# A change to a kernel

A Trainium2 kernel in Tile. Each change is traced through the code before it is run; then its result is given, and at the end why.

## The inputs

From the reference program:

~~~python
kernel_name = 'mk_gnn_preln_d1_gnn_r8_da88e5'
~~~

The reference program's inputs, by name, type and shape:

~~~text
x: float32 [12500, 128]
src: int32 [412500]
dst: int32 [412500]
edge_attr_64: float32 [412500, 64]
L0_gnn_Wn: float32 [128, 128]
L0_gnn_bn: float32 [128]
L0_gnn_Wq: float32 [128, 128]
L0_gnn_bq: float32 [128]
L0_gnn_Wk: float32 [128, 128]
L0_gnn_bk: float32 [128]
L0_gnn_Wv: float32 [128, 128]
L0_gnn_bv: float32 [128]
L0_gnn_We: float32 [64, 128]
L0_gnn_be: float32 [128]
L0_gnn_A1: float32 [384, 128]
L0_gnn_b1: float32 [128]
L0_gnn_A2: float32 [128, 8]
L0_gnn_b2: float32 [8]
L0_gnn_gamma: float32 [128]
L0_gnn_beta: float32 [128]
~~~

## The kernel

This version passes the check below. Parts that the changes do not touch are left out, as marked.

~~~python
from contextlib import ExitStack
from itertools import chain
import concourse.bass as bass
import concourse.tile as tile
from concourse import mybir
from concourse.bass import ds, ts
from concourse.masks import make_identity
from concourse._compat import with_exitstack
FP = mybir.dt.float32
BF = mybir.dt.bfloat16
F16 = mybir.dt.float16
I32 = mybir.dt.int32
U8 = mybir.dt.uint8
F8 = mybir.dt.float8e4
AF = mybir.ActivationFunctionType
ALU = mybir.AluOpType
AX = mybir.AxisListType
ET = mybir.EngineType
PSUM = bass.MemoryType.PSUM
DRAM = bass.MemoryType.DRAM
P = 128
D = 128
DE = 64
H = 8
EPS = 1e-5
SLOPE = 0.2
SUPER = 8
WIN = 42
QUAD = 4
UNIT = (2, 3, 4)
RING = 72
RROWS = 20
UNIT_TILES = 12
LANES = 8
QBLOCKS = 12
TABS = 3
OUT = 128
STR = 5
DIG = 10
PIECE = 100
ROW = 2 * D + 1
MARK = 2048.0
MAGIC = float(3 << 22)
NGRP = 4
AHEAD_GRP = 6
NB = 4
FIRST = 1
BEHIND = 3
AHEAD = 140
LEAD = 4
SURE = 3.75
CHUNKS = ((57, 4), (46, 4), (46, 4), (45, 4), (45, 4), (45, 4), (45, 4), (33, 3), (24, 2), (17, 2))
BECAUSE = "worked out within these bounds on the chip"
def _ceil(a, b):
    return -(-a // b)
def mixed(*jobs):
    jobs = [[g, max(n, 1), 0] for g, n in jobs]
    while jobs:
        job = min(jobs, key=lambda j: (j[2] + 0.5) / j[1])
        try:
            next(job[0])
            job[2] += 1
        except StopIteration:
            jobs.remove(job)
            continue
        yield
def interleave(*jobs):
    for _ in mixed(*jobs):
        pass
def some_steps(job, n):
    for _ in range(n):
        next(job, None)
        yield
class Later:
    def __init__(self):
        self.now = 0
        self.todo = {}
    def after(self, steps, job):
        self.todo.setdefault(self.now + steps, []).append(job)
    def step(self):
        self.now += 1
        for job in self.todo.pop(self.now, []):
            job()
    def rest(self):
        while self.todo:
            self.step()
            yield
@with_exitstack
def kernel_body(ctx: ExitStack, tc: tile.TileContext, n_edges, x, src, dst, ea, w_nv, w_qt, w_kt,
                    w_et, a1, a2, rows, cols, b2, out):
    nc = tc.nc
    NP = x.shape[0]
    NTN = NP // P
    NT = src.shape[1]
    NG = NT // SUPER
    NBIN = DIG * DIG
# ... lines 97 to 100 left out
    for i, (n, _) in enumerate(CHUNKS):
# ... lines 102 to 104 left out
    NC = len(chunks)
# ... lines 106 to 129 left out
    NU = max(units_in)
    def quads_of(ct, nb):
        apart = [(s * ct + a, s * ct + min(a + QUAD, ct)) for s in range(nb) for a in range(0, ct, QUAD)]
        whole = [(a, min(a + QUAD, nb * ct)) for a in range(0, nb * ct, QUAD)]
        return apart if len(apart) == len(whole) else whole
    units = []
    start = 0
    for c, (_, _, ct, _) in enumerate(chunks):
# ... lines 138 to 149 left out
    const = ctx.enter_context(tc.tile_pool(name="const", bufs=1))
    keep = ctx.enter_context(tc.tile_pool(name="keep", bufs=1))
    dram = ctx.enter_context(tc.tile_pool(name="dram", bufs=1, space=DRAM))
    hn_tab = dram.tile([NP, D], FP, name="hn_tab")
    q_tab = dram.tile([NP, 3 * D], BF, name="q_tab")
    kv_tab = dram.tile([NP, 6 * D], BF, name="kv_tab")
    off_d = dram.tile([NT, P], U8, name="off_d")
    pl_d = dram.tile([4 * most_tiles, P], U8, name="pl_d")
    qrow_d = dram.tile([P, NT], I32, name="qrow_d")
    flag_d = dram.tile([P, NT], FP, name="flag_d")
    tab = dram.tile([spare + 8 * STR * P, ROW], FP, name="tab")
    late = ctx.enter_context(tc.tile_pool(name="late", bufs=1))
# ... lines 162 to 165 left out
    def wait_for(ins, other, reason):
        tc.add_manual_dep(ins, other.name, mybir.DependencyInfo(mybir.DependencyClass.Sync, mybir.DependencyReason.DATA),
                          reason=reason)
    def clear_ends(c):
        size = chunks[c][2] * P
        k = size - from_slot[c]
        for b in range(NTN if k > 0 else 0):
            at = base_of[c] + (b + 1) * size
            i = nc.sync.dma_start(out=tab[at - k:at, :].rearrange("(p j) r -> p (j r)", j=2), in_=blank[0:k // 2, :])
            for other in chain(*sent[:c]):
                tc.declare_no_dep(i.ins, other, reason="edges of the chunks before take no slot that is zeroed")
            ends_of[c].append(i.ins)
            yield
    ident = const.tile([P, P], FP, name="ident")
    make_identity(nc, ident)
    ident_b = const.tile([P, P], BF, name="ident_b")
    nc.vector.tensor_copy(ident_b, ident)
    ones = const.tile([P, P], FP, name="ones")
    nc.vector.memset(ones, 1.0)
    scratch = ExitStack()
    once = scratch.enter_context(tc.tile_pool(name="once", bufs=1))
    first = once.tile([P, P], FP, name="first")
# ... lines 188 to 190 left out
    nc.vector.scalar_tensor_tensor(first, ident, MARK, first, op0=ALU.mult, op1=ALU.add)
    first_b = const.tile([P, P], F16, name="first_b")
    nc.vector.tensor_copy(first_b, first)
    rest_b = const.tile([P, P], F16, name="rest_b")
    nc.vector.tensor_sub(rest_b, ones, first)
    def iota(name, n, base, step, mult, kind=FP, p=P, pattern=None):
        i = once.tile([p, n], I32, name=name + "_i")
        nc.gpsimd.iota(i, pattern=pattern or [[step, n]], base=base, channel_multiplier=mult)
        f = const.tile([p, n], kind, name=name)
        nc.vector.tensor_copy(f, i)
        return f
    slot_of = [iota(f"slot_of{c}", ct, 0, 1, ct) for c, (_, _, ct, _) in enumerate(chunks)]
    filled = [late.tile([P, NTN], FP, name=f"filled{c}") for c in range(4)]
    carry = [late.tile([P, NTN], FP, name=f"carry{c}") for c in range(2)]
    hole = late.tile([P, 8], FP, name="hole")
    hole_i = late.tile([P, 8], I32, name="hole_i")
    zeros = late.tile([P, ROW], FP, name="zeros")
    nc.vector.memset(zeros, 0.0)
    shift_of = [late.tile([P, 1], FP, name=f"shift_of{c}") for c in range(2)]
    iota_f = iota("iota_f", P, 1, 1, 0)
    bins_f = iota("bins_f", NBIN, 0, 1, 0)
    bins_b = const.tile([P, NBIN, STR], BF, name="bins_b")
# ... lines 213 to 217 left out
    rows_in = const.tile([STR * DIG, DIG], FP, name="rows_in")
# ... lines 219 to 221 left out
    same = const.tile([STR * DIG, STR], FP, name="same")
    first_row = once.tile([STR * DIG, 1], FP, name="first_row")
# ... lines 224 to 226 left out
    third = const.tile([P, 1], FP, name="third")
# ... lines 228 to 232 left out
    a2_sb = const.tile([P, 32], FP, name="a2_sb")
    nc.vector.memset(a2_sb, 0.0)
    nc.scalar.dma_start(out=a2_sb[:, :H], in_=a2)
    b2_all = const.tile([P, H + 1], FP, name="b2_all")
# ... lines 237 to 240 left out
    w_ea = const.tile([P, 2, D], FP, name="w_ea")
    pools = [ctx.enter_context(tc.tile_pool(name="count", bufs=2)), ctx.enter_context(tc.tile_pool(name="plan", bufs=1)),
             ctx.enter_context(tc.tile_pool(name="ps_c", bufs=1, space=PSUM))]
    beside = []
    def pools_of(c):
        return beside if c == 1 else pools
    ps_t = ctx.enter_context(tc.tile_pool(name="ps_t", bufs=1, space=PSUM))
    t_bank = ps_t.tile([P, 512], FP, name="t_bank")
    with tc.tile_pool(name="bias_row", bufs=1) as bp:
        b2_row = bp.tile([1, 32], FP, name="b2_row")
# ... lines 251 to 257 left out
    beta3 = const.tile([3, D], BF, name="beta3")
# ... lines 259 to 261 left out
    place1 = keep.tile([P, NT], U8, name="place1")
    block = keep.tile([P, NT], U8, name="block")
    base_i = keep.tile([1, NG], I32, name="base_i")
    trips = keep.tile([1, NC + 1], I32, name="trips")
    left = keep.tile([P, 1], FP, name="left")
    nc.vector.memset(left, 0.0)
    t_end = n_edges // P
    live = keep.tile([P, NT - t_end + 1], FP, name="live")
    slots = {}
    bounds = {}
    def index(c):
        g0, n, _, _ = chunks[c]
        t0, m = g0 * SUPER, n * SUPER
        raw_src, raw_dst = (xp.tile([P, most_cols], I32, name=name)[:, :m] for name in ("raw_src", "raw_dst"))
# ... lines 276 to 278 left out
        whole, f, offset = (xp.tile([P, most_cols + STR], FP, name=name)[:, :m] for name in ("whole", "f", "offset"))
# ... lines 280 to 287 left out
        head = xp.tile([1, NG], FP, name="head")
# ... lines 289 to 296 left out
        nc.vector.scalar_tensor_tensor(raw_src, f, float(P), whole, op0=ALU.mult, op1=ALU.add)
        inside = xp.tile([P, most_cols + STR], FP, name="whole")[:, :m]
# ... lines 299 to 312 left out
        for k, at in enumerate(range(0, m, QUAD * P)):
# ... lines 314 to 318 left out
            off_t = xp.tile([P, QUAD, P], U8, name=f"off_t{k % 2}")
# ... lines 320 to 328 left out
    def index_steps(c):
        return 12 + 2 * _ceil(chunks[c][1] * SUPER, QUAD * P)
    def whole_run():
        if t_end < NT:
            e_i = xp.tile([P, NT - t_end], I32, name="e_i")
            nc.gpsimd.iota(e_i, pattern=[[P, NT - t_end]], base=t_end * P, channel_multiplier=1)
            nc.vector.tensor_scalar(live[:, :NT - t_end], e_i, float(n_edges), None, op0=ALU.is_lt)
        bound_i = xp.tile([1, NG], I32, name="bound_i")
        nc.gpsimd.iota(bound_i, pattern=[[AHEAD, NG]], base=FIRST * NB * P - BEHIND * AHEAD - WIN, channel_multiplier=0)
        bounds["all"] = xp.tile([1, NG], FP, name="bound")
        nc.vector.tensor_scalar(bounds["all"], bound_i, float(NP - WIN), None, op0=ALU.min)
# ... lines 340 to 342 left out
    def count(c):
        g0, n, _, _ = chunks[c]
        cp, ip, ps_c = pools_of(c)
        hist = ps_c.tile([P, 512], FP, name="run")
# ... lines 347 to 351 left out
        for p0 in range(first_tile, last_tile, piece):
            w = min(piece, last_tile - p0)
            deep = ip.tile([P, piece if c == 0 else NBIN * STR // 2], FP, name="f" if c == 0 else "deep")
# ... lines 355 to 357 left out
            hi = cp.tile([P, piece], BF, name="hi")
# ... lines 359 to 361 left out
            lo = ip.tile([P, piece], BF, name="lo")
# ... lines 363 to 366 left out
            for t0 in range(0, w, wide):
                groups = _ceil(min(wide, w - t0), STR)
                if c == 0:
                    both = [xp.tile([P, wide * DIG], F16, name=f"one{i}_{t0 // wide % 2}") for i in range(2)]
                else:
                    one = cp.tile([P, NBIN, STR], F16, name="one").rearrange("p a b -> p (a b)")
# ... lines 373 to 387 left out
        below[c] = so = pools_of(c)[1].tile([STR * DIG, STR + 1, DIG], FP, name="below")
# ... lines 389 to 394 left out
    def plan(c):
        ct = chunks[c][2]
        _, ip, ps_c = pools_of(c)
        bank = ps_c.tile([P, 512], FP, name="run")
        tens = ip.tile([P, NBIN * STR // 2], FP, name="deep")[:STR * DIG, 0:NBIN]
# ... lines 400 to 404 left out
        least = ip.tile([P, 2], FP, name="least")
# ... lines 406 to 437 left out
    def values(row, engine, high):
        return nc.values_load_multi_w_load_instructions(
            row, engines=[engine], min_val=0, max_val=high, skip_runtime_bounds_check_because=BECAUSE)[1]
    def place_slots(c):
        g0, n, ct, tiles = chunks[c]
# ... lines 443 to 445 left out
        slots[c] = [late.tile([P, batch], I32, name=f"slots{c % 2}_{k}") for k in range(_ceil(nt, batch))]
        flags = {}
        first_none = max(0, t_end - g0 * SUPER)
        run = ps_c.tile([P, 512], FP, name="run")
        strips = run[:, :STR * NBIN].rearrange("p (b s) -> p b s", s=STR)
        half = DIG // 2
        for a in range(0, DIG, half):
            tens = ip.tile([P, NBIN * STR // 2], FP, name="deep")[:STR * DIG, :]
# ... lines 454 to 465 left out
        def select(t0):
            m = min(STR, nt - t0)
            if t0 % batch == 0:
                w = min(batch, nt - t0)
                near[:] = [cp.tile([P, batch], BF, name="near")]
                nc.vector.tensor_copy(near[0][:, :w], block[:, g0 * SUPER + t0:g0 * SUPER + t0 + w])
            one = cp.tile([P, NBIN, STR], F16, name="one")
            nc.vector.tensor_tensor(
                one[:, :, :m], bins_b[:, :, :m],
                near[0][:, t0 % batch:t0 % batch + m].unsqueeze(1).to_broadcast([P, NBIN, m]), op=ALU.is_equal)
            ones_of[t0] = one[:, :, :m]
        def add(t0, matrix):
            o = ones_of[t0]
            nc.tensor.matmul(strips[:, :, :o.shape[2]], lhsT=matrix, rhs=o, start=False, stop=False, skip_group_check=True)
        to_put = []
        def put_flags():
            for t0, t1, rank in to_put:
                nc.sync.dma_start(out=flag_d[:, g0 * SUPER + t0:g0 * SUPER + t1], in_=rank[:, :t1 - t0])
            to_put.clear()
        def settle(t0, t1):
# ... lines 486 to 490 left out
            rank = cp.tile([P, 8 * STR], FP, name="rank")
# ... lines 492 to 494 left out
            to = cp.tile([P, 8 * STR], FP, name="to")
            if c < NC - 1:
                nxt = chunks[c + 1][2] * P
                far = cp.tile([P, 8 * STR], FP, name="far")
# ... lines 499 to 511 left out
            some = cp.tile([P, 1], FP, name="some")
# ... lines 513 to 516 left out
        for t0 in range(0, nt, STR):
# ... lines 518 to 523 left out
            if t0 == done:
                flags[t0] = cp.tile([P, batch], FP, name="num")
# ... lines 526 to 533 left out
    def ready(c):
        yield from count(c)
        yield from plan(c)
        yield from place_slots(c)
    def ready_steps(c):
        nt = chunks[c][1] * SUPER
        return _ceil(nt, (8 if c == 0 else 5) * STR) + 4 + 2 * _ceil(nt, STR)
    def ready_planned():
        return _ceil(chunks[0][1] * SUPER, 8 * STR) + 3
    def ready_enough():
        return ready_steps(0) - 2 * _ceil(chunks[0][1] * SUPER, STR) + 2 * 8 + 1
    def nodes():
        xts, hns, partss, rests, tpos, hTs, means, sqs, rs, mp = {}, {}, {}, {}, {}, {}, {}, {}, {}, {}
        size = {b: min(NB, NTN - b * NB) for b in range(_ceil(NTN, NB))}
        def load(b):
            n = size[b]
            xts[b] = np_.tile([P, NB, D], FP, name="xt")
            nc.sync.dma_start(out=xts[b][:, :n, :], in_=x_c[:, b * NB:b * NB + n, :])
        def centre(b):
            n, y = size[b], xts[b][:, :size[b], :]
            mean = np_.tile([P, NB], FP, name="mean_n")
            nc.vector.tensor_reduce(mean[:, :n], y, AX.X, ALU.add)
            nc.vector.tensor_scalar(mean[:, :n], mean[:, :n], 1.0 / D, None, op0=ALU.mult)
            nc.vector.tensor_sub(y, y, mean[:, :n].unsqueeze(2).to_broadcast([P, n, D]))
        def square(b):
            n = size[b]
            sqs[b] = np_.tile([P, NB, D], FP, name="sq_n")
            nc.scalar.activation(sqs[b][:, :n, :], xts[b][:, :n, :], AF.Square)
        def spread(b):
            n = size[b]
            var = np_.tile([P, NB], FP, name="var_n")
            nc.vector.tensor_reduce(var[:, :n], sqs.pop(b)[:, :n, :], AX.X, ALU.add)
            rs[b] = np_.tile([P, NB], FP, name="rstd_n")
            nc.vector.tensor_scalar(rs[b][:, :n], var[:, :n], 1.0 / D, EPS, op0=ALU.mult, op1=ALU.add)
        def root(b):
            nc.scalar.activation(rs[b][:, :size[b]], rs[b][:, :size[b]], AF.Sqrt)
        def scale(b):
            n, y = size[b], xts[b][:, :size[b], :]
            r = rs.pop(b)
            nc.vector.reciprocal(r[:, :n], r[:, :n])
            nc.vector.tensor_mul(y, y, r[:, :n].unsqueeze(2).to_broadcast([P, n, D]))
        def turn(b):
            tpos[b] = tps.tile([P, NB, P], FP, name="tp")
            xt = xts.pop(b)
            for j in range(size[b]):
                nc.tensor.transpose(tpos[b][:, j, :], xt[:, j, :], ident)
        def relu(b):
            n = size[b]
            hTs[b] = np_.tile([P, NB, P], FP, name="hT")
            nc.scalar.activation(hTs[b][:, :n, :], tpos.pop(b)[:, :n, :], AF.Relu)
            hns[b] = np_.tile([P, NB, D], FP, name="hn")
            partss[b] = np_.tile([P, NB, 3, 3 * D], BF, name="parts")
        def project(b, j):
            mp[b, j] = mps.tile([P, 4, D], FP, name="mp")
            flat = mp[b, j].rearrange("p a d -> p (a d)")
            nc.tensor.matmul(flat, lhsT=hTs[b][:, j, :], rhs=w_all.rearrange("p a d -> p (a d)"), start=True, stop=False,
                             skip_group_check=True)
            nc.tensor.matmul(flat, lhsT=once3, rhs=bias3, start=False, stop=True, skip_group_check=True)
        def keep_h(b, j):
            nc.scalar.activation(hns[b][:, j, :], mp[b, j][:, 0, :], AF.Copy)
        def upper(b, j):
            nc.scalar.activation(partss[b][:, j, 0, :], mp[b, j][:, 1:4, :].rearrange("p a d -> p (a d)"), AF.Copy)
        def lower(b, j):
            rests[b, j] = rest = np_.tile([P, 3 * D], FP, name="rest")
            nc.vector.tensor_sub(rest, mp.pop((b, j))[:, 1:4, :].rearrange("p a d -> p (a d)"), partss[b][:, j, 0, :])
        def middle(b, j):
            nc.scalar.activation(partss[b][:, j, 1, :], rests[b, j], AF.Copy)
        def lowest(b, j):
            nc.vector.tensor_sub(partss[b][:, j, 2, :], rests.pop((b, j)), partss[b][:, j, 1, :])
        def store(b):
            t0, n = b * NB, size[b]
            parts = partss.pop(b)[:, :n]
            for s in range(3):
                i = nc.sync.dma_start(out=kv_c[:, t0:t0 + n, ts(s, 2 * D)], in_=parts[:, :, s, D:])
                for other in win_loads:
                    tc.declare_no_dep(i.ins, other, reason="windows before lie in nodes that were done by then")
            nc.scalar.dma_start(out=hn_c[:, t0:t0 + n, :], in_=hns.pop(b)[:, :n, :])
            for s in range(3):
                nc.scalar.dma_start(out=q_c[:, t0:t0 + n, ts(s, D)], in_=parts[:, :, s, 0:D])
            stored[0] += n
        when = {}
        def at(t, order, job, *args):
            when.setdefault(t, []).append((order, len(when.get(t, ())), job, args))
# ... lines 617 to 638 left out
    acc = ctx.enter_context(tc.tile_pool(name="acc", bufs=1)).tile([P, NTN, D], FP, name="acc")
    most = late.tile([P, 1], FP, name="most")
    sums = late.tile([P, 1], FP, name="sums")
    less_of = [late.tile([P, NU], FP, name=f"less_of{c}") for c in range(2)]
    nothing = late.tile([P, 1], FP, name="nothing")
    nc.vector.memset(nothing, 1e30)
    sums_of = [late.tile([P, NU], FP, name=f"sums_of{c}") for c in range(2)]
    def sum_chunk(c, most_in):
# ... lines 647 to 650 left out
        if c > 0:
            fade = late.tile([P, 1], FP, name="fade_sums")
# ... lines 653 to 656 left out
        part = late.tile([P, 1], FP, name="part_sums")
# ... lines 658 to 660 left out
    def newest(top_of, old, new, pool):
        top = pool.tile([P, 1], FP, name="top")
        nc.vector.tensor_reduce(top, top_of, AX.X, ALU.max)
        nc.tensor.transpose(t_bank[0:1, 0:P], top, ident)
        top1 = pool.tile([1, 1], FP, name="top1")
        nc.vector.tensor_reduce(top1, t_bank[0:1, 0:P], AX.X, ALU.max)
        nc.tensor.matmul(t_bank[:, 0:1], lhsT=ones[0:1, :], rhs=top1, start=True, stop=True)
        shift = pool.tile([P, 2], FP, name="shift")
# ... lines 669 to 671 left out
        fade = pool.tile([P, 1], FP, name="fade")
        nc.scalar.activation(fade, shift[:, 1:2], AF.Exp, bias=shift[:, 0:1], scale=1.0)
        return fade, shift[:, 0:1]
    rring = ctx.enter_context(tc.tile_pool(name="pr", bufs=1)).tile([P, RROWS, ROW], FP, name="row")
    main = ctx.enter_context(ExitStack())
    p2 = main.enter_context(tc.tile_pool(name="p2", bufs=3))
    p1 = main.enter_context(tc.tile_pool(name="p1", bufs=2))
    ps_row = main.enter_context(tc.tile_pool(name="ps_row", bufs=2, space=PSUM))
    xp = setup.enter_context(tc.tile_pool(name="index", bufs=1))
# ... lines 681 to 683 left out
    np_ = setup.enter_context(tc.tile_pool(name="nodes", bufs=2))
    node_steps = nodes()
    for _ in range(15):
        next(node_steps)
    weights = setup.enter_context(tc.tile_pool(name="weights", bufs=1))
    blank = weights.tile([P, 2 * ROW], FP, name="blank")
    nc.vector.memset(blank, 0.0)
    w_all = weights.tile([P, 4, D], FP, name="w_all")
    bias_all = weights.tile([P, 4, D], FP, name="bias_all")
    bias3 = weights.tile([3, 4 * D], BF, name="bias3")
    once3 = weights.tile([3, P], BF, name="once3")
    nc.vector.memset(once3, 1.0)
    with tc.tile_pool(name="prep", bufs=1) as prep, tc.tile_pool(name="prep_ps", bufs=1, space=PSUM) as pps:
        row_bc = prep.tile([P, 3, D], FP, name="row_bc")
# ... lines 698 to 701 left out
        a1_sb = prep.tile([P, 3, D], FP, name="a1_sb")
        nc.sync.dma_start(out=a1_sb, in_=a1.rearrange("(s p) d -> p s d", p=P))
        wt = prep.tile([P, 3, D], FP, name="wt")
        for i, w in enumerate((w_qt, w_kt, w_et)):
            nc.sync.dma_start(out=wt[:, i, :], in_=w)
        col = prep.tile([P, 3], FP, name="col")
        nc.sync.dma_start(out=col, in_=cols)
        fold = pps.tile([P, 4, D], FP, name="fold")
# ... lines 710 to 714 left out
        colb = prep.tile([P, 3, P], FP, name="colb")
        for i in range(3):
            nc.vector.tensor_copy(colb[:, i, :], col[:, i:i + 1].to_broadcast([P, P]))
        bias_ps = pps.tile([P, D], FP, name="bias_ps")
# ... lines 719 to 724 left out
        mean = prep.tile([P, 4], FP, name="mean_w")
# ... lines 726 to 730 left out
        beta = prep.tile([1, D], FP, name="beta")
        beta_parts = prep.tile([1, 3, D], BF, name="beta_parts")
        nc.scalar.dma_start(out=beta, in_=rows[4:5, :])
        bias_parts = prep.tile([1, 3, 4 * D], BF, name="bias_parts")
# ... lines 735 to 745 left out
    tps = setup.enter_context(tc.tile_pool(name="t_ps", bufs=1, space=PSUM))
    mps = setup.enter_context(tc.tile_pool(name="m_ps", bufs=2, space=PSUM))
    beside += [setup.enter_context(tc.tile_pool(name="count1", bufs=2)), setup.enter_context(tc.tile_pool(name="plan1", bufs=1)),
               setup.enter_context(tc.tile_pool(name="ps_c1", bufs=1, space=PSUM))]
    def nodes_for(g):
        while stored[0] * P < min(NP, FIRST * NB * P + AHEAD * (g - BEHIND)):
            next(node_steps)
    def first_nodes():
        while stored[0] < FIRST * NB and next(node_steps, 0) is None:
            yield
    first_ready = ready(0)
    for _ in indexing:
# ... lines 758 to 761 left out
    interleave((some_steps(first_ready, rest), rest), (first_nodes_done, 24))
    def scatter(c, g, k, row):
        g0 = chunks[c][0]
        m = min(P, n_edges - (g * SUPER + k) * P)
        if m > 0:
            t = (g - g0) * SUPER + k
            assert c < 2 or loaded[0] >= first_unit[c - 1] - 1
            i = nc.gpsimd.indirect_dma_start(
                out=tab[:, :], out_offset=bass.IndirectOffsetOnAxis(ap=slots[c][t // (8 * STR)][:m, t % (8 * STR):t % (8 * STR) + 1], axis=0),
                in_=row[:m, :], in_offset=None)
            for other in [*(sent[c - 1] if c else ()), *sent[c]][1 - LANES:]:
                tc.declare_no_dep(i.ins, other, reason="every edge has a slot of its own")
            for other in loads_of[c - 1] if c else ():
                tc.declare_no_dep(i.ins, other, reason="the edges of a chunk go to its own part of the table and the next")
            for other in chain(*ends_of[c + 1:]):
                tc.declare_no_dep(i.ins, other, reason="edges of the chunks before take no slot that is zeroed")
            if t == 0:
                for other in loads_of[c - 2] if c > 1 else ():
                    wait_for(i.ins, other, "the next part of the table has been read")
                assert c == 0 or c >= TABS or from_slot[c] == chunks[c][2] * P or len(ends_of[c]) == NTN
                for other in ends_of[c] if c < TABS else ():
                    wait_for(i.ins, other, "zeros are written before edges")
            sent[c].append(i.ins)
    halves = SUPER // 2
    loaded = [-1]
    taken = [0]
    def next_bank(c):
        taken[0] += 1
        if c > 0 and taken[0] % 3 == 0:
            return t_bank
        return ps_row.tile([P, 512], FP, name="row_ps")
    def first_stage():
        chunk_of = [c for c, (_, n, _, _) in enumerate(chunks) for _ in range(n)]
        win_v = kv_tab.rearrange("n (s d) -> (n s) d", s=3)
        later = Later()
        got = {}
        state = {}
        def load(g):
            c = chunk_of[g]
            g0, n, _, _ = chunks[c]
            i = g - g0
            ea_g = p2.tile([P, halves * P], FP, name="ea_t")
            nc.sync.dma_start(out=ea_g, in_=ea[g])
            if i % 8 == 0:
                state["bases"] = values(base_i[0:1, g:g + min(8, g0 + n - g)], ET.SP, NP - WIN)
            kv = p2.tile([3 * WIN, 2 * D], BF, name="kv")
            nodes_for(g if c == 0 else NG)
            i = nc.sync.dma_start(out=kv, in_=win_v[ds(state["bases"][i % 8] * 3, 3 * WIN), :])
            win_loads.append(i.ins)
            offs = p2.tile([3 * WIN, SUPER * P], U8, name="offs")
            nc.sync.dma_start(out=offs, in_=off_d[g * SUPER:(g + 1) * SUPER, :].rearrange("t e -> (t e)").unsqueeze(0)
                              .to_broadcast([3 * WIN, SUPER * P]))
            got[g] = ea_g, kv, offs
        def select(g):
            ea_g, kv, offs = got[g]
            sel = p1.tile([3 * WIN, SUPER * P], F8, name="sel")
            for k in range(2):
                part = ts(k, halves * P)
                nc.vector.tensor_scalar(sel[:, part], offs[:, part], third[:3 * WIN, :], None, op0=ALU.is_equal, saturate=False)
            got[g] = ea_g, kv, sel
        def evict(g, k, bank):
            at = (g * halves + k) * 2 % RROWS
            row = rring[:, at:at + 2, :]
            if k % 2 == 0:
                nc.scalar.activation(rring[:, at:at + 4, 0:1].rearrange("p (k b) r -> p k (b r)", b=2),
                                     place1[:, g * SUPER:(g + 1) * SUPER].rearrange("p (b k) -> p k b", b=2)[:, k:k + 2, :],
                                     AF.Copy)
            nc.scalar.activation(row[:, :, 1:ROW], bank, AF.Copy)
            for b in range(2):
                scatter(chunk_of[g], g, b * halves + k, row[:, b, :])
        load(0)
        load(1)
        select(0)
        for g in range(NG):
            for k in range(halves):
                later.step()
                ea_g, kv, sel = got[g]
                bank = next_bank(chunk_of[g]).rearrange("p (b d) -> p b d", b=2)
                nc.tensor.matmul(bank[:, :, 0:D], lhsT=ea_g[:, ts(k, P)], rhs=w_ea, start=True, stop=False,
                                 skip_group_check=True)
                for b in range(2):
                    nc.tensor.matmul(bank[:, b, :], lhsT=sel[:, ts(b * halves + k, P)], rhs=kv, start=False, stop=True,
                                     skip_group_check=True)
                later.after(1, lambda g=g, k=k, bank=bank: evict(g, k, bank))
                if k == 0 and g + 2 < NG:
                    load(g + 2)
                if k == 1 and g + 1 < NG:
                    select(g + 1)
                while chunk_of[g] == 0 and node_at[0] * chunks[0][1] * halves < node_at[1] * (g * halves + k + 1):
                    next(node_steps, None)
                    node_at[0] += 1
                yield
        yield from later.rest()
    def second_stage():
        rows_of, qws, plss, state = {}, {}, {}, {}
        held = pb.tile([P, RING, ROW], FP, name="rows_of")
        held_q = pb.tile([P, QBLOCKS, 3 * D], BF, name="qw")
        state["s_ps"] = ps_s.tile([P, 512], FP, name="s_ps")
        nc.vector.memset(state["s_ps"], 0.0)
        def load(i):
            w = units[i]
            c, b, nb, ct, n = w["c"], w["b"], w["nb"], w["ct"], w["n"]
            assert len(sent[c]) == min((chunks[c][0] + chunks[c][1]) * SUPER, _ceil(n_edges, P)) - chunks[c][0] * SUPER
            loaded[0] = i
            rows_of[i] = held[:, place_of[i]:place_of[i] + n, :]
            at = base_of[c] + b * ct * P
            got = nc.sync.dma_start(out=rows_of[i].rearrange("p (u j) r -> p u j r", u=nb),
                                    in_=tab[at:at + nb * ct * P, :].rearrange("(u p j) r -> p u j r", p=P, u=nb))
            for other in sent[c + 1] if c + 1 < NC else ():
                tc.declare_no_dep(got.ins, other, reason="the edges of a chunk go to its own part of the table and the next")
            for other in chain(sent[c][-2 * LANES:], holes_of[c][-2 * LANES:]):
                wait_for(got.ins, other, "a block's edges are in the table before it is read")
            loads_of[c].append(got.ins)
        def load_q(i):
            b, nb = units[i]["b"], units[i]["nb"]
            qws[i] = held_q[:, q_place[i]:q_place[i] + nb, :]
            nc.sync.dma_start(out=qws[i], in_=q_tab.rearrange("(p t) d -> p t d", p=P)[:, b:b + nb, :])
        def places(i):
            n = units[i]["n"]
            state["turned", i] = bank = next_bank(units[i]["c"] + 1)
            nc.tensor.transpose(bank[:n, 0:P], rows_of[i][:, 0:n, 0:1].rearrange("p j r -> p (j r)"), ident)
        def put_places(i):
            n = units[i]["n"]
            plT = p3.tile([most_tiles, P], U8, name=f"plT{i % 2}")
            nc.scalar.activation(plT[:n, :], state.pop(("turned", i))[:n, 0:P], AF.Copy)
            at = i % 4 * most_tiles
            queue = nc.sync if units[i]["c"] == NC - 1 else nc.scalar
            queue.dma_start(out=pl_d[at:at + n, :], in_=plT[:n, :])
        def spread_places(i):
            n = units[i]["n"]
            plss[i] = p1.tile([P, most_tiles * P], U8, name="pls")
            at = i % 4 * most_tiles
            nc.sync.dma_start(out=plss[i][:, 0:n * P], in_=pl_d[at:at + n, :].rearrange("t e -> (t e)").unsqueeze(0)
                              .to_broadcast([P, n * P]))
        def select(i):
            n = units[i]["n"] * P
            size = QUAD * P if units[i]["c"] < NC - 1 else n
            sel = p1.tile([P, most_tiles * P], F8, name="sel_q")
            for a in range(0, n, size):
                b = min(a + size, n)
                nc.vector.tensor_scalar(sel[:, a:b], plss[i][:, a:b], part1, None, op0=ALU.is_equal, saturate=False)
            plss[i] = sel
        def turn(i, q):
            a, b = units[i]["quads"][q]
            ct = units[i]["ct"]
            h_ps = ps_h.tile([P, QUAD * P], FP, name="h_ps")
# ... lines 908 to 916 left out
        def steep(i, q):
            a, b = units[i]["quads"][q]
            m = b - a
            h_ps = state.pop((i, q))[:, 0:m * P]
            low = p3.tile([P, QUAD * P], FP, name="low")[:, 0:m * P]
            nc.scalar.activation(low, h_ps, AF.Copy, scale=SLOPE)
            nc.vector.tensor_max(rows_of[i][:, a:b, 1:D + 1],
                                 h_ps.rearrange("p (j e) -> p j e", j=m), low.rearrange("p (j e) -> p j e", j=m))
        def heads_of(i):
            n = units[i]["n"]
            for r in range(4):
                nc.tensor.matmul(state["s_ps"][32 * r:32 * (r + 1), 0:n * 32].rearrange("p (t e) -> p t e", t=n), lhsT=a2_sb,
                                 rhs=rows_of[i][:, 0:n, 1 + 32 * r:1 + 32 * (r + 1)], start=True, stop=True,
                                 skip_group_check=True)
        def by_slot(i):
            n = 32 * units[i]["n"]
            state["zt"] = p3.tile([P, most_tiles * 32], FP, name="zt")
            nc.vector.transpose(state["zt"][:, 0:n], state["s_ps"][:, 0:n])
        def scores(i):
            w = units[i]
            c, b, nb, ct, n = w["c"], w["b"], w["nb"], w["ct"], w["n"]
            none = ps.tile([P, most_tiles], FP, name="none")[:, 0:n]
            nc.vector.tensor_tensor(none.rearrange("p (u j) -> p u j", u=nb), slot_of[c].unsqueeze(1).to_broadcast([P, nb, ct]),
                                    filled[c % 4][:, b:b + nb].unsqueeze(2).to_broadcast([P, nb, ct]), op=ALU.is_ge)
            summed = ps.tile([P, most_tiles], FP, name="summed")[:, 0:n]
# ... lines 942 to 945 left out
            state["score", i] = score = ps.tile([P, most_tiles], FP, name="score")
            state["top"] = ps.tile([P, 1], FP, name="top_of")
            nc.vector.tensor_tensor_reduce(score[:, 0:n], summed, none, 1.0, -3e38, op0=ALU.add, op1=ALU.max,
                                           accum_out=state["top"])
        def spread_top(i):
            nc.tensor.matmul(state["s_ps"][:, 0:P], lhsT=state["top"].to_broadcast([P, P]), rhs=ident, is_transpose=True,
                             start=True, stop=True, skip_group_check=True)
        def before(i):
            return less_of[units[i - 1]["c"] % 2][:, units[i - 1]["u"]:units[i - 1]["u"] + 1] if i > 0 else nothing
        def greatest(i):
            c, u = units[i]["c"], units[i]["u"]
            nc.vector.tensor_scalar(state["s_ps"][:, 0:P], state["s_ps"][:, 0:P], -1.0, before(i), op0=ALU.mult, op1=ALU.min,
                                    accum_out=less_of[c % 2][:, u:u + 1])
        def pieces(i):
            w = units[i]
            old = unit_of[w["c"] - 1]
            return w["b"] // old, (w["b"] + w["nb"] - 1) // old - w["b"] // old + 1
        def exponentials(i):
            c, u, n = units[i]["c"], units[i]["u"], units[i]["n"]
            score = state["score", i][:, 0:n]
            less = less_of[c % 2][:, u:u + 1]
            nc.scalar.activation(score, score, AF.Exp, bias=less, accum_out=sums_of[c % 2][:, u:u + 1])
            if c > 0:
                u0, k = pieces(i)
                state["fade", i] = ps.tile([P, UNIT[-1]], FP, name="fade_of")
                nc.scalar.activation(state["fade", i][:, 0:k], less_of[1 - c % 2][:, u0:u0 + k], AF.Exp, bias=less, scale=-1.0)
        def add_weights(c):
            sum_chunk(c, p3.tile([P, NU], FP, name="most_in"))
        def weights(i, q):
            state["w", i, q] = ws = []
            a, b = units[i]["quads"][q]
            for t in range(a, b):
                w = pw.tile([P, P], FP, name="w")
                ws.append(w)
                if units[i]["c"] == NC - 1 and t == b - 1:
                    state["peak", i, q] = w, t
                    continue
                nc.vector.tensor_scalar(w, iota_f, rows_of[i][:, t, 0:1], state["score", i][:, t:t + 1],
                                        op0=ALU.is_equal, op1=ALU.mult)
        def peaks(i, q):
            w, t = state.pop(("peak", i, q))
            nc.scalar.activation(w, iota_f, AF.Abs, bias=rows_of[i][:, t, 0:1], scale=-1.0)
            nc.scalar.activation(w, w, AF.Relu, bias=state["score", i][:, t:t + 1], scale=-4.0)
        def products(i, q):
            ct = units[i]["ct"]
            if q == 0:
                state["o_ps"] = ps_o.tile([P, 512], FP, name="o_ps")
            for t, w in enumerate(state.pop(("w", i, q)), units[i]["quads"][q][0]):
                nc.tensor.matmul(state["o_ps"][:, ts(t // ct, D)], lhsT=w, rhs=rows_of[i][:, t, D + 1:ROW], start=t == 0,
                                 stop=t % ct == ct - 1, skip_group_check=True)
        def add_sums(i):
            w = units[i]
            c, b, nb = w["c"], w["b"], w["nb"]
            state.pop(("score", i))
            if c == 0:
                nc.vector.tensor_copy(acc[:, b:b + nb, :].rearrange("p a d -> p (a d)"), state["o_ps"][:, 0:nb * D])
                return
            fade = state.pop(("fade", i))
            u0, n = pieces(i)
            for k in range(n):
# ... lines 1006 to 1011 left out
        def at(when, turn_, job, *args):
            plan_of.setdefault(when, []).append((turn_, len(plan_of[when]) if when in plan_of else 0, job, args))
        for i, w in enumerate(units):
            c, nq = w["c"], w["nq"]
            qs = range(len(w["quads"]))
            t = 2 * w["start"]
            at(load_at(i), 2, load, i)
            at(max(load_at(i), q_free[i]), 2, load_q, i)
            first = t - 11
            at(first, 3, places, i)
            at(first + 1, 0, put_places, i)
            at(first + (5 if nq > 2 else 4), 0, spread_places, i)
            at(t - 1, 3, select, i)
            for q in qs:
# ... lines 1026 to 1033 left out
            at(t + 3, 2, exponentials, i)
            if w["u"] == units_in[c] - 1 and c < NC - 1:
                at(t + 4, 4, add_weights, c)
            t = 2 * w["start"] + w["lag"]
# ... lines 1038 to 1043 left out
        for when in range(min(plan_of), max(plan_of) + 1):
            for _, _, job, args in sorted(plan_of.get(when, []), key=lambda j: j[:2]):
                job(*args)
            yield
    def ring(size, length, done):
        place, owner, free = [], [None] * size, []
        for i, w in enumerate(units):
            at = place[-1] + length(units[i - 1]) if i else 0
            if at + length(w) > size:
                at = 0
            place.append(at)
            free.append(max((done(units[j]) for j in owner[at:at + length(w)] if j is not None), default=None))
            owner[at:at + length(w)] = [i] * length(w)
        return place, free
    place_of, free_at = ring(RING, lambda w: w["n"], lambda w: 2 * (w["start"] + w["nq"] - 1) + w["lag"])
    q_place, q_free = ring(QBLOCKS, lambda w: w["nb"], lambda w: 2 * (w["start"] + w["nq"]))
    q_free = [-1000 if t is None else t for t in q_free]
    load_times = []
    for i, w in enumerate(units):
        t = 2 * w["start"] - (19 if w["nq"] > 2 else 17)
        t = t if free_at[i] is None else max(t, free_at[i])
        load_times.append(max(t, load_times[-1] + (1 if w["u"] else LEAD + 1)) if i else t)
    def load_at(i):
        return load_times[i]
    def all_sums():
        nu, un = units_in[NC - 1], unit_of[NC - 1]
        most_in = late.tile([P, NU], FP, name="most_in")
        most_of = late.tile([P, nu, un], FP, name="most_of")
        nc.vector.tensor_scalar(most, less_of[(NC - 1) % 2][:, nu - 1:nu], -1.0, None, op0=ALU.mult)
        sum_chunk(NC - 1, most_in)
        nc.vector.tensor_copy(most_of, most_in[:, 0:nu].unsqueeze(2).to_broadcast([P, nu, un]))
        return most_of.rearrange("p u b -> p (u b)")[:, 0:NTN]
    def count_left():
        nc.tensor.matmul(t_bank[:, 0:1], lhsT=ones, rhs=left, start=True, stop=True)
        nc.vector.tensor_scalar(trips[:, NC:NC + 1], t_bank[0:1, 0:1], 0.0, None, op0=ALU.is_gt)
    flag_of = []
    def any_left():
        flag_of.append(nc.values_load(trips[0:1, NC:NC + 1], min_val=0, max_val=1, skip_runtime_bounds_check_because=BECAUSE))
        yield
    def other_edges(most_of):
        with tc.tile_pool(name="others", bufs=1) as op, tc.tile_pool(name="others_ps", bufs=1, space=PSUM) as ops_:
            for arm in tc.Switch(flag_of[0], 2):
                if arm == 0:
                    continue
                with tc.For_i(0, NG, 1) as g:
                    b2_bc = op.tile([P, H], FP, name="b2_bc")
                    nc.sync.dma_start(out=b2_bc, in_=b2.to_broadcast([P, H]))
                    nc.vector.tensor_scalar(b2_bc, b2_bc, bend / H, None, op0=ALU.mult)
                    ea_t = op.tile([P, halves * P], FP, name="ea_t")
                    nc.sync.dma_start(out=ea_t, in_=ea.rearrange("g p f -> p g f")[:, ds(g, 1), :].rearrange("p a f -> p (a f)"))
                    to = op.tile([P, SUPER], I32, name="to_n")
                    nc.sync.dma_start(out=to, in_=dst[:, ds(g * SUPER, SUPER)])
                    qrow = op.tile([P, SUPER], I32, name="qrow_n")
                    nc.sync.dma_start(out=qrow, in_=qrow_d[:, ds(g * SUPER, SUPER)])
                    flag = op.tile([P, SUPER], FP, name="flag")
                    nc.sync.dma_start(out=flag, in_=flag_d[:, ds(g * SUPER, SUPER)])
                    qf = op.tile([P, SUPER], FP, name="qf")
                    nc.vector.tensor_copy(qf, qrow)
                    blk = op.tile([P, SUPER], FP, name="blk")
# ... lines 1103 to 1106 left out
                    pl = op.tile([P, SUPER], FP, name="pl")
                    nc.vector.scalar_tensor_tensor(pl, blk, -float(P), qf, op0=ALU.mult, op1=ALU.add)
                    row_f = op.tile([P, SUPER], FP, name="row_f")
# ... lines 1110 to 1112 left out
                    z = op.tile([P, SUPER, H], FP, name="z_n")
                    v = op.tile([P, SUPER, D], FP, name="v_n")
                    for k in range(SUPER):
                        kv = op.tile([P, 6 * D], BF, name="kv_n")
                        nc.gpsimd.indirect_dma_start(out=kv, out_offset=None, in_=kv_tab[:, :],
                                                     in_offset=bass.IndirectOffsetOnAxis(ap=to[:, k:k + 1], axis=0))
                        qr = op.tile([P, 3 * D], BF, name="qr")
                        nc.gpsimd.indirect_dma_start(out=qr, out_offset=None, in_=q_tab[:, :],
                                                     in_offset=bass.IndirectOffsetOnAxis(ap=qrow[:, k:k + 1], axis=0))
                        whole = op.tile([P, 2 * D], FP, name="whole_n")
# ... lines 1123 to 1129 left out
                        bank = ops_.tile([P, 512], FP, name="bank")
# ... lines 1131 to 1133 left out
                        low = op.tile([P, D], FP, name="low_n")
                        nc.vector.tensor_scalar(low, hid, SLOPE, None, op0=ALU.mult)
                        nc.vector.tensor_max(hid, hid, low)
                        bank = ops_.tile([P, 512], FP, name="bank")
                        nc.tensor.transpose(bank[:, 0:P], hid, ident)
                        hT = op.tile([P, P], FP, name="hT_n")
                        nc.vector.tensor_copy(hT, bank[:, 0:P])
                        bank = ops_.tile([P, 512], FP, name="bank")
# ... lines 1142 to 1144 left out
                    sc = op.tile([P, SUPER], FP, name="sc")
                    nc.vector.tensor_reduce(sc, z, AX.X, ALU.add)
                    nc.vector.tensor_scalar(sc, sc, 1.0 / bend, None, op0=ALU.mult)
                    none = op.tile([P, SUPER], FP, name="none_n")
# ... lines 1149 to 1152 left out
                    part = op.tile([P, 1], FP, name="part_n")
# ... lines 1154 to 1159 left out
                    with tc.For_i(0, NTN, 1) as b:
                        here = op.tile([P, SUPER], FP, name="here")
                        nc.vector.tensor_tensor(here, blk, bins_f[:, ds(b, 1)].to_broadcast([P, SUPER]), op=ALU.is_equal)
                        bank = ops_.tile([P, 512], FP, name="bank")
                        for k in range(SUPER):
                            w = op.tile([P, P], FP, name="w_n")
# ... lines 1166 to 1171 left out
    tiles = []
    spare_rows = rring.rearrange("p j r -> p (j r)")
    early = RROWS * ROW // (2 * NGRP * D)
    def fetch(k, pair):
        t0, n = groups[k]
        tiles.append(pair)
        xt, hn = pair
        nc.sync.dma_start(out=hn, in_=hn_v[:, t0:t0 + n, :])
        nc.sync.dma_start(out=xt, in_=x_v[:, t0:t0 + n, :])
    def fetch_early():
        for k in range(early):
            at = 2 * NGRP * D * k
            fetch(k, [spare_rows[:, at + i * NGRP * D:at + (i + 1) * NGRP * D].rearrange("p (t d) -> p t d", t=NGRP)
                      for i in range(2)])
            yield
# ... lines 1187 to 1189 left out
    first = first_stage()
    for c in range(NC + 1):
# ... lines 1192 to 1215 left out
        if c == 0:
# ... lines 1217 to 1221 left out
            pb = main.enter_context(tc.tile_pool(name="pb", bufs=1))
            ps = main.enter_context(tc.tile_pool(name="ps", bufs=5))
            pq = main.enter_context(tc.tile_pool(name="pq", bufs=4))
            pw = main.enter_context(tc.tile_pool(name="pw", bufs=8))
            p3 = main.enter_context(tc.tile_pool(name="p3", bufs=1))
            ps_h = main.enter_context(tc.tile_pool(name="ps_h", bufs=2, space=PSUM))
            ps_s = main.enter_context(tc.tile_pool(name="ps_s", bufs=1, space=PSUM))
            ps_o = main.enter_context(tc.tile_pool(name="ps_o", bufs=1, space=PSUM))
# ... lines 1230 to 1236 left out
    with tc.tile_pool(name="last", bufs=1, reuse_waits="tile") as lp:
        gamma = lp.tile([P, D], FP, name="gamma")
        ones3 = lp.tile([3, P], BF, name="ones3")
        nc.vector.memset(ones3, 1.0)
        def fetch_late(k):
            fetch(k, [lp.tile([P, NGRP, D], FP, name=f"{v}{k}")[:, :groups[k][1], :] for v in ("xt", "hn")])
# ... lines 1243 to 1251 left out
        rinv = lp.tile([P, 1], FP, name="rinv")
        nc.vector.reciprocal(rinv, t_bank[:, 0:1])
        nc.vector.tensor_scalar(part_of, part_of, rinv, None, op0=ALU.mult)
        var = lp.tile([P, NTN], FP, name="var")
        with tc.tile_pool(name="out_ps", bufs=5, space=PSUM) as ops_:
            for k, ((t0, n), (xt, hn)) in enumerate(zip(groups, tiles)):
# ... lines 1258 to 1261 left out
                bank = ops_.tile([P, NGRP, D], FP, name="out_ps")[:, :n, :]
# ... lines 1263 to 1280 left out
def kernel(x, src, dst, edge_attr_64, **weights):
# ... lines 1282 to 1289 left out
    def columns(v):
        return np.ascontiguousarray(np.pad(v, (0, edges - e)).reshape(edges // P, P).T)
# ... lines 1292 to 1308 left out
    ins = [nc.dram_tensor(f"in_{k}", a.shape, mybir.dt.from_np(a.dtype), kind="ExternalInput").ap()
           for k, a in arrays.items()]
    out = nc.dram_tensor("out", (nodes, D), FP, kind="ExternalOutput").ap()
# ... lines 1312 to 1316 left out
~~~

## The check

Each version is built for the chip and then run in the instruction-level simulator with its race detector on. The run must end, and the outputs must be finite and agree with the reference within bounds. A version can fail by a data race, a semaphore race, a deadlock, NaN or inf, wrong values, a read of memory that it has not written, or a refusal by the build. The simulator fills memory that was never written with NaN and refuses most reads of bytes that still belong to an earlier tile. Tile gives a tile its slot at its first write; tiles of one tag take their slots in the order in which the code first writes them, while other ready work may be reordered; a deadlock over slots is found when the kernel is built. The race detector takes semaphore waits and drains, with what follows from them, as order. Queue order serves between TensorE's matmuls and transposes, except in the row-tile case below; on another engine it does not order a compute instruction's write after an earlier compute instruction's read, whatever the distance. It also counts as data races, when nothing orders them, two engines on one PSUM bank and 32-partition quadrant, reads included; two matmuls from different row tiles of one tiling mode into one bank and quadrant; and two Pool instructions in which different Q7 cores both read or both write the same 16 partitions, the cores being counted from each operand's start partition. A wait on an engine's compute instruction covers its earlier compute instructions. Most reads of SBUF or PSUM bytes last written under another tensor's name are refused, padding included.

## Change 1, to the kernel above

~~~diff
--- before.py
+++ after.py
@@ -829,6 +829,26 @@
             nc.scalar.activation(row[:, :, 1:ROW], bank, AF.Copy)
             for b in range(2):
                 scatter(chunk_of[g], g, b * halves + k, row[:, b, :])
+        def evict_both(upper, lower, bank):
+            both = [half for half in (upper, lower) if half is not None]
+            if lower is not None and lower[1] % 2 == 0:
+                g, k, _ = lower
+                at = ((g * halves + k) * 2 + 1) % RROWS
+                spots = place1[:, g * SUPER:(g + 1) * SUPER].rearrange("p (b k) -> p k b", b=2)
+                if at + 4 <= RROWS:
+                    nc.scalar.activation(rring[:, at:at + 4, 0:1].rearrange("p (k b) r -> p k (b r)", b=2),
+                                         spots[:, k:k + 2, :], AF.Copy)
+                else:
+                    nc.scalar.activation(rring[:, at:at + 2, 0], spots[:, k, :], AF.Copy)
+                    for b in range(2):
+                        to = (at + 2 + b) % RROWS
+                        nc.scalar.activation(rring[:, to:to + 1, 0], spots[:, k + 1, b:b + 1], AF.Copy)
+            at = [((g * halves + k) * 2 + b + 1) % RROWS for g, k, b in both]
+            rows = rring[:, at[0]:at[0] + len(both), 1:ROW]
+            first = both[0][2] == 0
+            nc.scalar.activation(rows, bank[:, 1 if first else 0:2 if len(both) == 2 or first else 1, :], AF.Copy)
+            for (g, k, b), j in zip(both, at):
+                scatter(chunk_of[g], g, b * halves + k, rring[:, j, :])
         load(0)
         load(1)
         select(0)
@@ -836,13 +856,31 @@
             for k in range(halves):
                 later.step()
                 ea_g, kv, sel = got[g]
-                bank = next_bank(chunk_of[g]).rearrange("p (b d) -> p b d", b=2)
-                nc.tensor.matmul(bank[:, :, 0:D], lhsT=ea_g[:, ts(k, P)], rhs=w_ea, start=True, stop=False,
-                                 skip_group_check=True)
-                for b in range(2):
-                    nc.tensor.matmul(bank[:, b, :], lhsT=sel[:, ts(b * halves + k, P)], rhs=kv, start=False, stop=True,
+                if chunk_of[g] == 0:
+                    bank = next_bank(0).rearrange("p (b d) -> p b d", b=2)
+                    nc.tensor.matmul(bank[:, :, 0:D], lhsT=ea_g[:, ts(k, P)], rhs=w_ea, start=True, stop=False,
                                      skip_group_check=True)
-                later.after(1, lambda g=g, k=k, bank=bank: evict(g, k, bank))
+                    for b in range(2):
+                        nc.tensor.matmul(bank[:, b, :], lhsT=sel[:, ts(b * halves + k, P)], rhs=kv, start=False, stop=True,
+                                         skip_group_check=True)
+                    later.after(1, lambda g=g, k=k, bank=bank: evict(g, k, bank))
+                else:
+                    upper, bank = state.pop("half", (None, None))
+                    fresh = bank is None
+                    if fresh:
+                        bank = next_bank(chunk_of[g]).rearrange("p (b d) -> p b d", b=2)
+                    other = next_bank(chunk_of[g]).rearrange("p (b d) -> p b d", b=2)
+                    to = ((bank[:, 1, :], fresh), (other[:, 0, :], True))
+                    for b, (half, start) in enumerate(to):
+                        nc.tensor.matmul(half[:, 0:D], lhsT=ea_g[b * DE:(b + 1) * DE, ts(k, P)],
+                                         rhs=w_ea[b * DE:(b + 1) * DE, b, :], start=start, stop=False, skip_group_check=True)
+                    for b, (half, _) in enumerate(to):
+                        nc.tensor.matmul(half, lhsT=sel[:, ts(b * halves + k, P)], rhs=kv, start=False, stop=True,
+                                         skip_group_check=True)
+                    later.after(1, lambda up=upper, low=(g, k, 0), bank=bank: evict_both(up, low, bank))
+                    state["half"] = (g, k, 1), other
+                    if (g, k) == (NG - 1, halves - 1):
+                        later.after(1, lambda up=(g, k, 1), bank=other: evict_both(up, None, bank))
                 if k == 0 and g + 2 < NG:
                     load(g + 2)
                 if k == 1 and g + 1 < NG:
@@ -1018,7 +1056,7 @@
             at(load_at(i), 2, load, i)
             at(max(load_at(i), q_free[i]), 2, load_q, i)
             first = t - 11
-            at(first, 3, places, i)
+            at(first - 1, 3, places, i)
             at(first + 1, 0, put_places, i)
             at(first + (5 if nq > 2 else 4), 0, spread_places, i)
             at(t - 1, 3, select, i)
~~~

### Trace

**Step 1. The hunks.**
- Hunk 1 adds `evict_both`: ScalarE copies of `place1` and of a bank into `rring`, with rows shifted by +1, then `scatter`.
- Hunk 2 keeps chunk 0 as it was. For later chunks it splits the `ea` matmul into two K=64 matmuls (`DE` = 64, partitions 0-63 and 64-127) into two banks. The `other` bank is carried to the next step in `state["half"]`. It touches tag `row_ps` (bufs=2), `t_bank` and `taken`.
- Hunk 3 moves `places(i)` one step earlier; `put_places` stays at `first + 1`.

**Step 2. Values of the split matmul.** The old matmul wrote `bank[:, :, 0:D]` with K=128 against `w_ea` of shape [128, 2, 128]. The new one uses only the diagonal blocks `w_ea[b*64:(b+1)*64, b, :]`. The two agree if `w_ea` is block-diagonal; the lines that fill it are left out. `lhsT` and `rhs` start on the same partition (0 or 64), which matches the tile-position rule.

**Step 3. Written-bits.** Each bank is 512 fp32, two halves of 256 columns.
- Step s: `other[:, 0, 0:D]` with start=True clears the bank's bits and writes columns 0-127. The `kv` matmul over columns 0-255 adds on 0-127 and overwrites 128-255.
- Step s+1: `bank[:, 1, 0:D]` with start=`fresh`=False finds columns 256-383 clear and overwrites. Its `kv` matmul adds there and overwrites 384-511.
- At the first step of chunk 1, `fresh` is True, and half 1 starts its own group.

All outputs span 128 partitions, so the sums are right as long as nothing else uses the bank between the two steps.

**Step 4. Row tiles in one bank.** One bank now receives, in step s, a K=64 matmul from row tile 64 (b=1, half 0). In step s+1 it receives a K=64 matmul from row tile 0 (b=0, half 1). Both use the same tiling mode and all four quadrants. Question: does anything order them?

The TensorE queue holds:
- `ea` b0 into B(s-1)
- `ea` b1 into B(s)
- `kv` into B(s-1)
- `kv` into B(s)
- `ea` b0 into B(s)

The Trainium skill, "PSUM — Partial Sum Buffer", states that different row tiles cannot access one bank at the same time and that software must synchronize them. The halves are disjoint columns of one tile, so the two writes share no bytes. The check grants no queue order across row tiles.

The full-array `kv` matmul into B(s) (K=126) lies between them. It is queue-ordered after the first and before the second. If the detector chains these two edges, the pair is ordered; the Trainium skill does not say. A semaphore path would be a wait by step s+1's first matmul on something that followed step s's matmuls. `evict_both` of step s reads B(s-1), and only `other` of step s+1 reuses that slot, which is the second matmul. The first matmul has no such wait. This remains a possible race on every step.

**Step 5. Rotation of banks.** `next_bank` returns `t_bank` when `c > 0 and taken[0] % 3 == 0`, else a new `row_ps` tile. Chunk 0 takes 57·4 = 228 banks, plus any `places` calls. A bank's life used to be: written at step s, evicted at `later.step()` of s+1. Now it is written at s and s+1 and evicted at the start of s+2.

Without `places`:
- Chunk 1, step 0: `bank` = 229 (tile A) and `other` = 230 (tile B). Chunk 0's last tile is evicted just before.
- Step 1: A is evicted, `other` = 231 (`t_bank`).
- Step 2: B is evicted, 232 is a new tile.
- Step 3: `t_bank` is evicted, 233.

At most two banks are live after each eviction, so three suffice for the first stage alone.

**Step 6. `places` joins the rotation.** `places(i)` calls `next_bank(c + 1)` and holds the bank until `put_places`, now two second-stage steps later. At any point between first-stage steps s and s+1, two banks are live: B(s-1) is full and not yet evicted, and B(s) is half full. `places` takes the third, which is consistent with the rotation.

At step s+1, B(s-1) is evicted, and the rotation hands that position to `other`. At step s+2, B(s) is evicted, but the next position is the one `places` took. Three cases:
- **`places` got `t_bank` (count 3m).** Step s+1 takes 3m+1 and step s+2 takes 3m+2; both are tiles. Before: B(s-1) = 3m-2 and B(s) = 3m-1, both tiles. Step s+1 needs a slot and 3m-2 frees one; step s+2 uses the slot that 3m-1 frees. Step s+3 takes `t_bank`, which is safe only if `put_places` is already traced.
- **`places` got 3m+1.** B(s-1) = 3m-1 is a tile and B(s) = `t_bank`. Step s+1 takes 3m+2 in the freed slot. Step s+2 evicts `t_bank` and takes it. Step s+3 takes 3m+4 after 3m+2's eviction, which comes only at the start of s+3 and so in time.
- **`places` got 3m+2.** B(s-1) = `t_bank` and B(s) = 3m+1. Step s+1 evicts `t_bank` and retakes it. Step s+2 evicts 3m+1 and takes 3m+4.

This corrects the worry above: the positions work out. Two `places` calls between neighbouring first-stage steps, or three first-stage steps within two second-stage steps, could overwrite a live `t_bank`. The interleaving (lines 1192 to 1215) is left out.

**Step 7. Ring rows.** With j = g·4+k, half b goes to row (2j+b+1) % 20. Upper (j-1, b=1) is row 2j and lower (j, b=0) is row 2j+1. `at[0]` is even, so `at[0]+2` ≤ 20. Bank half 0 holds the upper and half 1 the lower, which matches `bank[:, 0:2]`.
- First call: g=57, j=228, row 457 % 20 = 17, slice `1:2`.
- Last call: `first` is False and the length is 1, so the slice is `0:1`.
- Places for even k: `at` = (2j+1) % 20 with j even gives 1, 5, 9, 13, 17. At 17 the else branch writes rows 17-18, 19 and 0, matching (k,0), (k,1), (k+1,0), (k+1,1).
- Row 0's previous occupant was scattered many steps before, and Tile orders the rewrite after that read.
- Chunk 0's last rows are (454, 455) % 20 = 14, 15, clear of 17-0.

**Step 8. Scatter order.** The (k, b=1) half goes out one step later. `t == 0` is still the first scatter of its chunk. For later chunks, the last tile of chunk c is sent two steps after its matmuls instead of one. `load` asserts `len(sent[c])` complete; `load_times` adds `LEAD + 1` at chunk starts, and the driving lines are left out. The final `later.after(1, ...)` is drained by `later.rest()`.

**Step 9. Other users of `t_bank`.** `count_left` writes `t_bank[:, 0:1]` with start=True. If traced while `t_bank` is half filled, it would spoil column 0 and the written-bits. Its call site is left out.

**Step 10. Weighing.** The indices, written-bits and rotation close on the printed lines. The open item is step 4: row tile 64 and then row tile 0 write one bank with no semaphore on the second. The full-array `kv` matmul into the same bank stands between them and is queue-ordered to both, and MATMULs start and end in program order. The riskiest new access is `half[:, 0:D]` with start=False into the carried bank. It is closed by the intervening `nc.tensor.matmul(half, lhsT=sel[...], rhs=kv, ...)` only if that order chains. The check's rule names the pair of row tiles directly and denies them queue order, and no printed line supplies a wait. A data race on the bank at chunk 1, step 1 is the forecast, with a pass close behind.

Verdict before the run: it fails with a data race (chance of passing: 42 in 100).

### Result

The version failed with a data race.

~~~text
PsumBankConflict: PSUM bank conflict (core 0): PE WRITE(row_ps_7521) and the earlier PE WRITE(row_ps_7521) both use PSUM bank 3, partitions 0-31, and nothing orders them: the earlier instruction is PE instruction #2578 and engine PE is only synchronized with PE instructions through #2576. PSUM collision: two Tensor Engine matmuls from different row tiles (stationary operands at SBUF partitions 64 and 0, tiling mode 64x128) write the same PSUM bank quadrant (partitions 0-127 and 0-127) without ordering. The PE array runs different row tiles of one tiling mode concurrently; on trn2 this is NRT error 1004 (PSUM_COLLISION) at 4 or more fp32 columns per matmul and silently wrong sums at 1-2 columns.
Prior Instruction I-7523 :  PE Matmult wait:S[Activation_49]>=734 out=[dt.float32@row_ps_7521_set:[[512, 128], [1, 128]]] in=[dt.float32@w_ea_194_set+16512:[[256, 64], [1, 128]], dt.float32@ea_t_7390_set+32768:[[512, 64], [1, 128]]] start_tensor_calc=True stop_tensor_calc=False tile_size=(64, 128) tile_position=(64, 0)  update:S[PE_49]++1
Current Instruction I-9049 :  PE Matmult out=[dt.float32@row_ps_7521_set+256:[[512, 128], [1, 128]]] in=[dt.float32@w_ea_194_set:[[256, 64], [1, 128]], dt.float32@ea_t_7390_set+128:[[512, 64], [1, 128]]] start_tensor_calc=False stop_tensor_calc=False tile_size=(64, 128) tile_position=(0, 0) 
~~~

## Why change 1 failed

Another version passed the same check. Against the failing version (the hunks that bear on the fault; one other is left out):

~~~diff
--- before.py
+++ after.py
@@ -865,22 +854,24 @@
                                          skip_group_check=True)
                     later.after(1, lambda g=g, k=k, bank=bank: evict(g, k, bank))
                 else:
-                    upper, bank = state.pop("half", (None, None))
+                    before, bank = state.pop("half", (None, None))
                     fresh = bank is None
                     if fresh:
                         bank = next_bank(chunk_of[g]).rearrange("p (b d) -> p b d", b=2)
                     other = next_bank(chunk_of[g]).rearrange("p (b d) -> p b d", b=2)
-                    to = ((bank[:, 1, :], fresh), (other[:, 0, :], True))
-                    for b, (half, start) in enumerate(to):
+                    b = k % 2
+                    to = ((b, bank[:, 1, :], fresh), (1 - b, other[:, 0, :], True))
+                    for b, half, start in to:
                         nc.tensor.matmul(half[:, 0:D], lhsT=ea_g[b * DE:(b + 1) * DE, ts(k, P)],
                                          rhs=w_ea[b * DE:(b + 1) * DE, b, :], start=start, stop=False, skip_group_check=True)
-                    for b, (half, _) in enumerate(to):
+                    for b, half, _ in to:
                         nc.tensor.matmul(half, lhsT=sel[:, ts(b * halves + k, P)], rhs=kv, start=False, stop=True,
                                          skip_group_check=True)
-                    later.after(1, lambda up=upper, low=(g, k, 0), bank=bank: evict_both(up, low, bank))
-                    state["half"] = (g, k, 1), other
+                    both = [before, (g, k, k % 2, 1)] if before else [(g, k, k % 2, 1)]
+                    later.after(1, lambda both=both, bank=bank: evict_both(both, bank))
+                    state["half"] = (g, k, 1 - k % 2, 0), other
                     if (g, k) == (NG - 1, halves - 1):
-                        later.after(1, lambda up=(g, k, 1), bank=other: evict_both(up, None, bank))
+                        later.after(1, lambda both=[state["half"][0]], bank=other: evict_both(both, bank))
                 if k == 0 and g + 2 < NG:
                     load(g + 2)
                 if k == 1 and g + 1 < NG:
~~~

The loop `to = ((bank[:, 1, :], fresh), (other[:, 0, :], True))` with `enumerate` fixes b=1 (partitions 64-127) for `other` and b=0 (partitions 0-63) for the carried `bank`. `other` becomes the next step's `bank` through `state["half"]`. So one tile gets I-7523 (tile_position (64, 0), start True, columns 0-127), then I-9049 (tile_position (0, 0), start False, offset 256) with no wait. The deciding rule comes from the check, the message and the Trainium skill, "PSUM — Partial Sum Buffer": different row tiles may not use one bank at once, and software must synchronize them. The `kv` matmuls issued between the two did not count as order. In the original, one K=128 matmul wrote `bank[:, :, 0:D]`, so no row tiles met.

The repair sets `b = k % 2` for `bank` and `1 - b` for `other`. `other` at step k uses row tile 1 − k%2, and step k+1 writes it with (k+1)%2, the same tile. The wrap from 3 to 0 agrees, since `halves` is 4. This cures the fault: the two K=64 matmuls that write a carried bank use one row tile.

The message and that page give error 1004 for such a collision at 4 or more columns; these have 128. Whether the intervening `kv` matmuls keep the pair apart on a chip is not run.

The trace in hindsight. Step 4 decided it: row tile 64, then row tile 0, into one bank, with no wait on the second matmul, as I-9049 shows. Two side remarks are false, and neither bears on the fault. Step 4 says that `other` of step s+1 reuses the slot of B(s-1); in step 5's own listing, step 1 evicts A and `other` takes `t_bank`. Step 6 says that step s+2 comes to the position `places` took; it comes to the position of B(s), and the position of `places` comes at step s+3, as the cases listed there show.

The result settles the doubt of steps 4 and 10: the `kv` matmul between the pair does not chain the order in the checker. I-9049 reads `ea_t` at column 128 (k=1), which fits step 10's "chunk 1, step 1", likely.

Step 2 rested on the left-out fill of `w_ea`; the passing version keeps the same slices. Steps 6, 8 and 9 rested on left-out driving lines; the passing version keeps that bank rotation and eviction delay, so they raised no fault in that run.

To carry over. When a K=128 matmul is split into K=64 halves and a PSUM bank is carried from one loop step to the next, list for each bank the start partition of every K=64 operand that writes it. Two different row tiles of one tiling mode in one bank and quadrant need a semaphore wait, an explicit drain or a reassignment; another matmul queued between them did not serve as order in this check.
